# A change to a kernel

A Trainium2 kernel in raw Bass. Each change is traced through the code before it is run; then its result is given, and at the end why.

## The inputs

From the reference program:

~~~python
kernel_name = 'mk_cond_resid_d2_seqx_r2_b3b03e'
~~~

The reference program's inputs, by name, type and shape:

~~~text
x: float32 [8, 512, 512]
fside_BxSxS_0: float32 [8, 512, 512]
itok_B_18_1004: int32 [8]
itok_B_0_7: int32 [8]
L0_cond_Wq: float32 [512, 512]
L0_cond_bq: float32 [512]
L0_cond_Wk: float32 [512, 512]
L0_cond_bk: float32 [512]
L0_cond_Wv: float32 [512, 512]
L0_cond_bv: float32 [512]
L0_cond_Wo: float32 [512, 512]
L0_cond_bo: float32 [512]
L0_cond_b_prev: float32 [1, 1, 512]
L0_cond_b_self: float32 [1, 1, 512]
L1_cond_W1: float32 [512, 2048]
L1_cond_b1: float32 [2048]
L1_cond_W2: float32 [2048, 384]
L1_cond_b2: float32 [384]
L1_cond_We: float32 [8, 2048, 128]
L1_cond_be: float32 [8, 128]
~~~

## The kernel

This version passes the check below. Parts that the changes do not touch are left out, as marked.

~~~python
import concourse.bass as bass
from concourse import mybir
from contextlib import ExitStack
F32 = mybir.dt.float32
F32R = mybir.dt.float32r
I32 = mybir.dt.int32
ALU = mybir.AluOpType
ACT = mybir.ActivationFunctionType
AX = mybir.AxisListType
MASKED = -(2.0 ** 100)
DMA = 16
def cond_resid_program(nc, x, seq2, prev_len, expert, Wq, bq, Wk, bk, Wv, bv, Wo, bo, b_prev, b_self,
                       W1, b1, W2, b2, We, be, out):
    B, S, D = x.shape
    P = 128
    C = D // P
    DH = 32
    HG = P // DH
    H = D // DH
    HID = W1.shape[1]
    KH = HID // P
    CS = W2.shape[1] // P
    SCALE = float(DH) ** -0.5
    TILES = HG * C
    PAIR = TILES // 2
    SUMS = HG * (C - 1)
    KM = 3 * DH + 1
    KS = KM + 2
    QUAD = 32
    assert (S, D, C, HG, H, KH, CS) == (512, 512, 4, 4, 16, 16, 3) and We.shape[2] == P
    attn_dram = nc.dram_tensor("attn_scratch", (B, C, P, S), F32, kind="Internal").ap()
    resid_dram = nc.dram_tensor("resid_scratch", (B, C, P, S), F32, kind="Internal").ap()
    own_dram = nc.dram_tensor("own_scratch", (2, C, DH, P), F32, kind="Internal").ap()
    den_dram = nc.dram_tensor("den_scratch", (C, DH, P), F32, kind="Internal").ap()
    mask_dram = nc.dram_tensor("mask_scratch", (B, 2, S), F32, kind="Internal").ap()
    keep = ExitStack()
    def sem(name):
        return keep.enter_context(nc.semaphore(name))
# ... lines 39 to 43 left out
    with keep:
        ps_score = [keep.enter_context(nc.psum_tensor(f"ps_score{i}", [P, 512], F32)) for i in range(2)]
        ps_max = [keep.enter_context(nc.psum_tensor(f"ps_max{i}", [P, 512], F32)) for i in range(3)]
        ps_num = keep.enter_context(nc.psum_tensor("ps_num", [P, 512], F32))
        ps_proj = [keep.enter_context(nc.psum_tensor(f"ps_proj{i}", [P, 512], F32)) for i in range(2)]
        def sb(name, shape, dt=F32):
            return keep.enter_context(nc.sbuf_tensor(name, shape, dt))
        ident = sb("ident", [P, P], F32R)
        bias_1 = sb("bias_1", [P, KH])
        bias_2 = sb("bias_2", [P, C])
        bv_col = sb("bv_col", [P, C])
        warm = sb("warm", [P, C])
        bo_col = sb("bo_col", [P, C])
        ids = sb("ids", [1, B], I32)
        one = ExitStack()
        def sb1(name, shape, dt=F32):
            return one.enter_context(nc.sbuf_tensor(name, shape, dt))
        w_hi = sb1("w_hi", [P, 3, C, D], F32R)
        w_lo = sb1("w_lo", [P, 3, C, D], F32R)
        in_hi = sb1("in_hi", [P, 2, C, S], F32R)
        in_lo = sb1("in_lo", [P, 2, C, S], F32R)
        parts = sb1("parts", [P, 4, S], F32R)
        k_lo, k_hi, q_hi, q_lo = (parts[:, n, :] for n in range(4))
        stacks = sb1("stacks", [P, 2, HG, 2, S], F32R)
        k_st, q_st = stacks[:, :, :, 0], stacks[:, :, :, 1]
        p_f = sb1("p_f", [P, TILES, S])
        before = one.enter_context(ExitStack())
        ident_f = before.enter_context(nc.sbuf_tensor("ident_f", [P, P], F32))
        len_i = before.enter_context(nc.sbuf_tensor("len_i", [B, 1], I32))
        len_f = before.enter_context(nc.sbuf_tensor("len_f", [B, 1], F32))
        pos_i = before.enter_context(nc.sbuf_tensor("pos_i", [B, S], I32))
        pos_f = before.enter_context(nc.sbuf_tensor("pos_f", [B, S], F32))
        mask = before.enter_context(nc.sbuf_tensor("mask", [B, S], F32))
        w_raw = before.enter_context(nc.sbuf_tensor("w_raw", [P, 3, C, D], F32))
        before.close()
        v_st = sb1("v_st", [P, C, S])
        p_sum = sb1("p_sum", [P, HG, S])
        v2 = sb1("v2", [P, 4, S])
        num = sb1("num", [P, 2, S])
        spread = sb1("spread", [P, 2, S])
        own_rows, over_den_rows = spread[:, 0], spread[:, 1]
        raw = sb1("raw", [P, 4, S])
        turned = sb1("turned", [P, 4, S])
        q_f = sb1("q_f", [P, S])
        qk_f = sb1("qk_f", [P, S])
        own_s0 = sb1("own_s0", [P, P])
        m_neg = sb1("m_neg", [P, P], F32R)
        less_hi = sb1("less_hi", [P, 1])
        m_col = sb1("m_col", [P, C, DH])
        sum_heads = sb1("sum_heads", [P, DH])
        ones = sb1("ones", [P, DH + HG - 1])
        bias = sb1("bias", [P, 3, C])
        b_in = sb1("b_in", [P, C, 2])
        b_qk = sb1("b_qk", [P, 2, C])
        own_s1 = sb1("own_s1", [P, P])
        den = sb1("den", [P, P])
        own_s = (own_s0, own_s1)
        one.close()
        two = ExitStack()
        def sb2(name, shape, dt=F32):
            return two.enter_context(nc.sbuf_tensor(name, shape, dt))
# ... lines 105 to 107 left out
        passing = two.enter_context(ExitStack())
        passing.enter_context(nc.sbuf_tensor("under_apart", [P, C - 1, HID], F32))
        apart = passing.enter_context(nc.sbuf_tensor("apart", [P, C, S], F32))
# ... lines 111 to 115 left out
        ending = two.enter_context(ExitStack())
        end_z = ending.enter_context(nc.sbuf_tensor("end_z", [P, C, S], F32))
        end_z_t = ending.enter_context(nc.sbuf_tensor("end_z_t", [P, C, S], F32))
# ... lines 119 to 128 left out
        staged = two.enter_context(ExitStack())
        w2_raw = staged.enter_context(nc.sbuf_tensor("w2_raw", [P, 2, 2, CS * P], F32))
# ... lines 131 to 141 left out
        bias_landed = sem("bias_landed")
        len_landed = sem("len_landed")
        mask_made = sem("mask_made")
        mask_landed = sem("mask_landed")
        masked = [[sem(f"masked{r}_{n}") for n in range(HG // 2)] for r in range(2)]
        consts_made = sem("consts_made")
        w_hi_made = sem("w_hi_made")
        w_lo_made = sem("w_lo_made")
        bias_mm = sem("bias_mm")
        bias_made = sem("bias_made")
        zeros_made = sem("zeros_made")
# ... lines 153 to 158 left out
        v_mm = sem("v_mm")
        q_f_made, q_hi_made, q_lo_made = sem("q_f_made"), sem("q_hi_made"), sem("q_lo_made")
        k_hi_made, k_lo_made = sem("k_hi_made"), sem("k_lo_made")
        v2_made = sem("v2_made")
        qk_f_made = sem("qk_f_made")
        v_made = sem("v_made")
        stacked = [[sem(f"stacked{r}_{j}") for j in range(HG)] for r in range(2)]
# ... lines 166 to 170 left out
        m_rows = sem("m_rows")
# ... lines 172 to 208 left out
        block = keep.enter_context(nc.Block())
# ... lines 210 to 223 left out
        def tiles_of_max(i):
            ends = (2, 4, 5, 7, 8, 10, 11, 13, 14, 15, TILES)
# ... lines 226 to 234 left out
        w2_row = {1: 2, 3: 3, 5: 4, 7: 5, 10: 6, 11: 7}
        first_y_at = {(3, 5): 0, (3, 8): 1, (3, 11): 2, (3, 14): 3}
        turn_x_at = {(3, 1): 0, (3, 2): 1, (3, 3): 2, (3, 4): 3}
        out_project_at = {(3, 3): 0, (3, 6): 1, (3, 9): 2, (3, 12): 3}
        def wide_source(n):
            if n < C:
                return Wo[P * n:P * (n + 1), :]
            k, at = (n - C) % C, (n - C) // C
            return W1[P * k:P * (k + 1), S * at:S * (at + 1)]
        def wide_parts(n):
            if n < C:
                return wo_hi[:, n], wo_lo[:, n]
            k, at = (n - C) % C, (n - C) // C
            return w1_hi[:, k, S * at:S * (at + 1)], w1_lo[:, k, S * at:S * (at + 1)]
        W2S = KH // 2
        def thirds_of(g, i, first):
            plain = (0, 1, 2, 4, 5, 7, 8, 9, 11, 12, 13, 14)
            slots = ((6, 6, 7, 7, 8, 9, 10, 11, 12, 12, 13, 14), plain, (0, 1, 2, 5, 6, 7, 8, 9, 11, 12, 13, 14), plain)[g]
            return [n for n, at in enumerate(plain if first else slots) if at == i]
        def value_thirds_of(i):
            return [n for n, at in enumerate((0, 0, 1, 1, 2, 2, 3, 3, 4, 4, 5, 5)) if at == i]
        v_out_at = {2: 0, 3: 1, 5: 2, 6: 3}
        def k_at(g, first):
            return 8 if g == 0 and not first else 4
# ... lines 259 to 265 stand in the diff
        def batches(eng, run):
            run(0, True, False)
            with eng.Fori(1, B - 1) as b:
                run(b, False, False)
            run(B - 1, False, True)
        m_s = ps_max[0][:, P:2 * P]
        ps_own = ps_max[2][:, 0:P]
        ps_den = ps_max[1][:, 0:P]
        ps_den_end = ps_score[0][:, 0:P]
        ps_hid = (ps_num, ps_max[2])
        first_x = tuple(turned[:, c] for c in range(C))
        def wide_buffer(n):
            return raw[:, n % 4] if n < EARLY else raw[:, (n - EARLY) % 3]
        first_o = ps_proj + ps_max[0:2]
        ps_out = ps_score + ps_max[0:2]
        first_a = (a_raw[:, 0], a_raw[:, 1], x_t[:, :], apart[:, 0])
        first_r = (x_raw[:, :], apart[:, 1], apart[:, 2], apart[:, 3])
        end_whole = (a_raw[:, 0], a_raw[:, 1], x_raw[:, :], x_t[:, :])
        @block.sync
        def _(sp):
            def column(dst, src, landed):
                sp.dma_start(dst, src.rearrange("(c p) -> p c", p=P), allow_slow_non_contiguous=True).then_inc(landed, DMA)
            def weights(n):
                sp.dma_start(w_raw[:, n], (Wq, Wk, Wv)[n].rearrange("(c p) n -> p c n", p=P)).then_inc(w_landed[n], DMA)
            def load(b, j):
                k = 8 * b + j
                src = x if j < C else seq2
                wait(sp, turn_made, k - 3)
                for q in range(P // QUAD):
                    sp.dma_start(raw[QUAD * q:QUAD * (q + 1), j % 4].rearrange("p (tb f) -> p tb f", f=QUAD),
                                 blocks(src, b, j % C, q)).then_inc(in_landed[j % 4], DMA)
            def stack_pair(b, c, n):
                G, r = C * b + c, c % 2
                if n == 0:
                    wait(sp, q_lo_made, G + 1)
                    wait(sp, k_lo_made, G + 1)
                if c < 2:
                    wait(sp, score_mm, TILES * (G - 2) + place_of(C - 1, 2 * n + 1) + 1)
                    sp.dma_start(f(k_st[KM - 1:KM, r, 2 * n:2 * n + 2]), mask_dram[bass.ds(b, 1)]).then_inc(masked[r][n], DMA)
                for j in (2 * n, 2 * n + 1):
                    wait(sp, score_mm, TILES * (G - 2) + place_of(C - 1, j) + 1)
                    rows = slice(DH * j, DH * (j + 1))
                    for part, pair in enumerate((parts[rows, 1:3], parts[rows, 0:3:2], parts[rows, 1:4:2])):
                        sp.dma_start(f(stacks[DH * part:DH * (part + 1), r, j]), f(pair)).then_inc(stacked[r][j], DMA)
            def maxima(b, c, tiles):
                G, r = C * b + c, c % 2
                sp.wait_ge(m_lo_made, G + 1)
                for t in tiles:
                    sp.dma_start(f(q_st[KM:KM + 2, r, :, P * t:P * (t + 1)]),
                                 f(m_neg[DH * t:DH * t + 2 * HG, :])).then_inc(m_landed[r], DMA)
            def own_weights(b, c):
                G = C * b + c
                sp.wait_ge(ow_stored, DMA * (G + 1))
                for j in range(HG):
                    sp.dma_start(own_rows[DH * j:DH * (j + 1), :].rearrange("k (t q) -> k t q", t=C),
                                 own_dram[c % 2, :, j].partition_broadcast(DH)).then_inc(ow_landed, DMA)
            def store_over_den():
                sp.wait_ge(rden_made, C * B)
                sp.wait_ge(over_den_landed, HG * DMA * (C * B - 1))
                sp.dma_start(den_dram.rearrange("t k q -> (t k) q"), den[:, :]).then_inc(den_stored, DMA)
            def spread_over_den():
                for j in range(HG):
                    sp.dma_start(over_den_rows[DH * j:DH * (j + 1), :].rearrange("k (t q) -> k t q", t=C),
                                 den_dram[:, j].partition_broadcast(DH)).then_inc(over_den_landed, DMA)
# ... lines 330 to 342 left out
            def attended(b, c):
                wait(sp, a_lo_made, C * b + c - 1)
                wait(sp, sum_z_made, C * (b - 1))
                sp.dma_start(a_raw[:, c % 2], attn_dram[bass.ds(b, 1), c].rearrange("o p s -> (o p) s")).then_inc(a_landed[c % 2], DMA)
            def first_attended():
                for j in range(HG):
                    sp.wait_ge(stacked[1][j], stack_count(B - 1, C - 1))
                for r in range(2):
                    sp.wait_ge(attn_stored[r], 2 * DMA)
                sp.wait_ge(v2_mm, C * B)
                for c in range(C):
                    sp.dma_start(first_a[c], attn_dram[0, c]).then_inc(a_landed[c % 2], DMA)
            def first_residual(c):
                for q in range(P // QUAD):
                    sp.dma_start(first_r[c][QUAD * q:QUAD * (q + 1), :].rearrange("p (tb f) -> p tb f", f=QUAD),
                                 blocks(x, 0, c, q)).then_inc(x_landed, DMA)
            def residual(b, c):
                wait(sp, x_made, C * b + c)
                for q in range(P // QUAD):
                    sp.dma_start(x_raw[QUAD * q:QUAD * (q + 1), :].rearrange("p (tb f) -> p tb f", f=QUAD),
                                 blocks(x, b, c, q)).then_inc(x_landed, DMA)
            weights(1)
            sp.dma_start(len_i[:, :], prev_len.rearrange("(b o) -> b o", o=1)).then_inc(len_landed, DMA)
            column(b_in[:, :, 0], b_prev.rearrange("a o d -> (a o d)"), b_in_landed[0])
# ... lines 367 to 378 stand in the diff
            sp.wait_ge(mask_landed, 2 * DMA)
            sp.wait_ge(ones_made[0], 1)
            for n in range(HG // 2):
                stack_pair(0, 0, n)
            sp.wait_ge(ones_made[1], 1)
            for n in range(HG // 2):
                stack_pair(0, 1, n)
            maxima(0, 0, range(C))
            own_weights(0, 0)
            for dst, src in ((bv_col[:, :], bv), (bo_col[:, :], bo), (bias_1[:, :], b1), (bias_2[:, 0:CS], b2)):
                sp.dma_start(dst, src.rearrange("(c p) -> p c", p=P), allow_slow_non_contiguous=True).then_inc(small_landed, DMA)
            sp.dma_start(ids[:, :], expert.rearrange("(o b) -> o b", o=1)).then_inc(ids_landed, DMA)
            def batch(b, first, last):
                for g in range(C):
                    more = not (last and g >= 2)
                    if g < 2 and not last:
                        for j in range(C * g, C * (g + 1)):
                            load(b + 1, j)
                    if last and g == 1:
                        for n in range(4):
                            wide(n)
                    if last and g == 2:
                        first_attended()
                        for c in range(C):
                            wide(C + c)
                            first_residual(c)
                    bound = not (last and g == C - 1)
# ... lines 406 to 527 left out
        def _(pool):
# ... lines 529 to 536 left out
            def own_value(b, c):
                G = C * b + c
                pool.wait_ge(ow_landed, HG * DMA * (G + 1))
                pool.wait_ge(v2_made, G + 1)
                pool.tensor_tensor(v2[:, c], v2[:, c], own_rows, ALU.mult).then_inc(ov_made, 1)
            def add_probabilities(b, g, n):
                G, (t, j) = C * b + g, added(n)
                i = place_of(t, j)
                pool.wait_ge(p_made, TILES * G + i + 1)
# ... lines 546 to 562 left out
            pool.wait_ge(w_lo_made, 3 * C)
            pool.wait_ge(bias_mm, 2)
            pool.wait_ge(mask_landed, 2 * DMA)
            pool.memset(ones[:, :], 0.0).then_inc(den_ones_made, 1)
            pool.wait_ge(den_ones_made, 1)
            pool.memset(ones[:, HG - 1:DH + HG - 1:HG], 1.0).then_inc(den_ones_made, 1)
# ... lines 569 to 595 left out
        def _(act):
            def weights_high(n):
                act.wait_ge(w_landed[n], DMA)
                for c in range(C):
                    act.copy(w_hi[:, n, c], w_raw[:, n, c]).then_inc(w_hi_made, 1)
            def in_high(b, j):
                k = 2 * C * b + j
                act.wait_ge(turn_made, k + 1)
                wait(act, k_mm if j < C else v2_mm, C * b)
                act.copy(in_hi[:, 1 - j // C, j % C], turned[:, j % 4]).then_inc(in_hi_made, 1)
# ... lines 606 to 613 left out
            def k_out(b, c):
                act.wait_ge(k_mm, C * b + c + 1)
                pb, pc = after(b, c, -1)
                for j in range(HG):
# ... lines 618 to 625 left out
            def v_out(b, t):
                act.wait_ge(v_mm, C * b + t + 1)
                wait(act, av_mm, C * C * b)
                act.copy(v_st[:, t], ps_proj[1 - t % 2][:, :]).then_inc(v_made, 1)
            def own_row(b, c):
                G = C * b + c
                act.wait_ge(own_mm, G + 1)
                wait(act, ow_stored, DMA * (G - 1))
                wait(act, den_made, G - 1)
                act.copy(own_s[c % 2][:, :], ps_own).then_inc(own_made, 1)
            def maxima(b, c, tiles):
                G, r = C * b + c, c % 2
                act.wait_ge(m_lo_made, G + 1)
                for t in tiles:
                    act.dma_start(f(q_st[KM:KM + 2, r, :, P * t:P * (t + 1)]),
                                  f(m_neg[DH * t:DH * t + 2 * HG, :])).then_inc(m_landed[r], DMA)
            def own_weight(b, c):
                G = C * b + c
                act.wait_ge(own_less_made, G + 1)
                wait(act, ov_made, G)
                act.activation(own_s[c % 2][:, :], own_s[c % 2][:, :], ACT.Exp, scale=SCALE).then_inc(ow_made, 1)
                wait(act, ow_landed, HG * DMA * (G - 1))
                act.wait_ge(ow_made, G + 1)
                act.dma_start(own_dram[c % 2].rearrange("t k q -> (t k) q"), own_s[c % 2][:, :]).then_inc(ow_stored, DMA)
            def store_over_den(b, c):
                G = C * b + c
                act.wait_ge(rden_made, G + 1)
                wait(act, over_den_landed, HG * DMA * G)
                act.dma_start(den_dram.rearrange("t k q -> (t k) q"), den[:, :]).then_inc(den_stored, DMA)
            def over_den(b, c):
                act.wait_ge(den_stored, DMA * (C * b + c + 1))
                for j in range(HG):
                    act.dma_start(over_den_rows[DH * j:DH * (j + 1), :].rearrange("k (t q) -> k t q", t=C),
                                 den_dram[:, j].partition_broadcast(DH)).then_inc(over_den_landed, DMA)
            def probabilities(b, g, i, whole_sums):
                G, (t, j) = C * b + g, tile_at(i)
                act.wait_ge(score_mm, TILES * G + i + 1)
                wait(act, av_mm, C * (G - 1) + t + 1)
                if whole_sums:
                    wait(act, sum_made, sums_of(G - 1, max(t, 1), j))
                else:
                    act.wait_ge(den_mm, G)
                act.activation(p_f[:, i], ps_score[i % 2][:, :], ACT.Exp, scale=SCALE).then_inc(p_made, 1)
            def wide_high(n):
                if n < EARLY:
                    act.wait_ge(wide_landed[n % 4], DMA * (n // 4 + 1))
                else:
                    act.wait_ge(late_landed[(n - EARLY) % 3], DMA * ((n - EARLY) // 3 + 1))
                if n == 0:
                    act.wait_ge(v2_mm, C * B)
                act.copy(wide_parts(n)[0], wide_buffer(n)).then_inc(wide_hi_made, 1)
            def attended_high(b, c, first=False):
                act.wait_ge(a_landed[c % 2], DMA * 2 if first else DMA * (2 * b + c // 2 + 1))
                wait(act, o_mm, C * b)
                a = first_a[c] if first else a_raw[:, c % 2]
                act.activation(a_hi[:, c], a, ACT.Identity, bias=bv_col[:, c:c + 1]).then_inc(a_hi_made, 1)
# ... lines 682 to 705 stand in the diff
                    project = not (last and g >= 2)
                    maximum = not (last and g == C - 1)
                    if last and g == C - 1:
                        act.wait_ge(small_landed, 4 * DMA)
                        act.wait_ge(score_mm, TILES * (C * B - 1))
                        for c in range(C):
                            attended_high(0, c, True)
                    for i in range(TILES):
                        if i == 12 and maximum:
                            own_row(*nxt)
                        if i == 15 and maximum:
                            own_weight(*nxt)
                        probabilities(b, g, i, not (last and g == C - 1 and i >= PAIR))
                        if i == 13 and maximum:
                            maxima(*nxt, range(2, C))
                        if i == 3 and not (first and g < 2):
                            over_den(*after(b, g, -2))
                        if i == 15 and not (first and g == 0):
                            store_over_den(*after(b, g, -1))
                        if i == 0 and maximum and not (first and g == 0):
                            v2_out(*nxt)
                        if g == 0 and not first and i in v_out_at:
                            v_out(b, v_out_at[i])
                        if not last:
                            for j in in_hi_at.get((g, i), ()):
                                in_high(b + 1, j)
                        if i == k_at(g, first) and project:
                            k_out(*nxt2)
                        if i == q_at(g, first) and project:
# ... lines 735 to 798 left out
                    if m == (6 if first else 4):
                        expert_high(b, 3)
                    for n in wide_row.get(m, ()) if first else ():
                        wide_high(n)
                    if not last and m in (6, 10, 14):
                        expert_high(b + 1, m // 4 - 1)
                    if not last and 3 <= m < 3 + C:
                        attended_high(b + 1, m - 3)
                    if not last and m == KH - 2:
                        y_high(b + 1, 0)
                if not last:
                    for c in range(1, C):
                        y_high(b + 1, c)
                    for c in range(2):
                        result(b, c)
                else:
                    for c in range(C):
                        end_result(c, (2, 3))
            batches(act, rows)
        @block.vector
        def _(dve):
            dve.memset(sum_heads[:, :], 0.0).then_inc(zeros_made, 1)
            dve.memset(f(stacks[KM - 1:KS, 0]), 1.0).then_inc(ones_made[0], 1)
            dve.wait_ge(zeros_made, 1)
# ... lines 823 to 828 stand in the diff
            dve.tensor_copy(ident[:, :], ident_f[:, :]).then_inc(zeros_made, 1)
# ... lines 830 to 836 stand in the diff
                    dve.wait_ge(w_hi_made, C * done + c + 1)
                    dve.tensor_tensor(w_lo[:, n, c], w_raw[:, n, c], f(w_hi[:, n, c]), ALU.subtract).then_inc(w_lo_made, 1)
            def turn(b, j):
                k = 2 * C * b + j
                dve.wait_ge(in_landed[j % 4], (P // QUAD) * DMA * (2 * b + j // 4 + 1))
                wait(dve, in_lo_made, k - 3)
                dve.transpose(turned[:, j % 4], raw[:, j % 4]).then_inc(turn_made, 1)
            def q_low(b, c):
                dve.wait_ge(q_hi_made, C * b + c + 1)
                dve.tensor_tensor(q_lo[:, :], q_f[:, :], f(q_hi[:, :]), ALU.subtract).then_inc(q_lo_made, 1)
            def k_low(b, c):
                dve.wait_ge(k_hi_made, C * b + c + 1)
                dve.scalar_tensor_tensor(out=k_lo[:, :], in0=ps_proj[1][:, :], scalar=bias[:, 1, c:c + 1],
                                         in1=f(k_hi[:, :]), op0=ALU.add, op1=ALU.subtract).then_inc(k_lo_made, 1)
            def qk(b, c):
                G = C * b + c
                dve.wait_ge(k2_mm, G + 1)
                dve.wait_ge(q_hi_made, G + 1)
                wait(dve, own_mm, G)
                dve.scalar_tensor_tensor(out=qk_f[:, :], in0=ps_proj[1][:, :], scalar=bias[:, 2, c:c + 1],
                                         in1=q_f[:, :], op0=ALU.add, op1=ALU.mult).then_inc(qk_f_made, 1)
            def maximum(b, c, n):
                G = C * b + c
                dve.wait_ge(max_mm, TILES * G + n + 1)
                if n == 0:
                    wait(dve, turn_mm, G)
                dve.tensor_reduce(m_col[:, n % C, n // C:n // C + 1], ps_max[n % 3][:, :], AX.X,
                                  ALU.max).then_inc(max_made, 1)
# ... lines 865 to 872 stand in the diff
                dve.wait_ge(turn_mm, G + 1)
                dve.tensor_tensor(m_s, ps_max[0][:, 0:P], own_s[c % 2][:, :], ALU.max).then_inc(m_s_made, 1)
            def m_parts(b, c):
                G = C * b + c
                dve.wait_ge(m_s_made, G + 1)
                pb, pc = after(b, c, -1)
                wait(dve, m_landed[pc % 2], C * DMA * (2 * pb + pc // 2 + 1))
                dve.tensor_scalar(m_neg[:, :], m_s, -1.0, None, ALU.mult).then_inc(m_hi_made, 1)
                dve.wait_ge(m_hi_made, G + 1)
                dve.scalar_tensor_tensor(out=m_neg[:, :], in0=f(m_neg[:, :]), scalar=less_hi[:, 0:1], in1=m_s,
                                         op0=ALU.mult, op1=ALU.subtract).then_inc(m_lo_made, 1)
            def own_less_max(b, c):
                dve.wait_ge(m_s_made, C * b + c + 1)
                dve.tensor_tensor(own_s[c % 2][:, :], own_s[c % 2][:, :], m_s, ALU.subtract).then_inc(own_less_made, 1)
            def numerator(b, g):
                G = C * b + g
                dve.wait_ge(ov_made, G + 1)
                dve.wait_ge(av_mm, C * (G + 1))
                wait(dve, attn_stored[g % 2], DMA * (2 * b + g // 2))
                dve.tensor_tensor(num[:, g % 2], ps_num[:, :], v2[:, g], ALU.add).then_inc(num_made, 1)
            def denominator(b, g, ps=ps_den):
                G = C * b + g
                dve.wait_ge(ow_made, G + 1)
                dve.wait_ge(den_mm, G + 1)
# ... lines 897 to 911 left out
                                         op0=ALU.add, op1=ALU.subtract).then_inc(a_lo_made, 1)
            def turn_x(b, c):
                n = C * b + c
                dve.wait_ge(x_landed, (P // QUAD) * DMA * (n + 1))
                wait(dve, y_f_made, n)
                dve.transpose(x_t[:, :], x_raw[:, :]).then_inc(x_made, 1)
            def turn_first_x(c):
                if c == 0:
                    dve.wait_ge(x_landed, (P // QUAD) * DMA * C)
                    dve.wait_ge(in_lo_made, 2 * C * B)
                dve.transpose(first_x[c], first_r[c]).then_inc(x_made, 1)
            def normalize(b, g):
                G, r = C * b + g, g % 2
                dve.wait_ge(over_den_landed, HG * DMA * (G + 1))
                dve.wait_ge(num_made, G + 1)
                dve.tensor_tensor(num[:, r], num[:, r], over_den_rows, ALU.mult).then_inc(attn_made, 1)
            def bias_sums(w):
                cols = ps_hid[w][:, 0:2 * C].rearrange("p (c s) -> p c s", s=2)
                for n, s in ((0, 1),) if w == 0 else ((1, 0), (2, 1)):
                    last = dve.tensor_tensor(bias[:, n, :], cols[:, :, s], b_qk[:, w, :], ALU.add)
                last.then_inc(bias_made, 1)
            weights_low(1, 0)
            for j in range(C):
                turn(0, j)
# ... lines 936 to 962 stand in the diff
                    project = not (last and g >= 2)
                    bound = not (last and g == C - 1)
                    started = not (first and g == 0)
                    if last and g == C - 1:
                        dve.wait_ge(small_landed, 4 * DMA)
                        for c in range(C):
                            attended_low(0, c, True)
                    for i in range(TILES):
                        if bound:
                            for n in tiles_of_max(i):
                                maximum(*nxt, n)
                        if i == 10 and bound:
                            maxima_rows(*nxt)
                        if not last:
                            for j in turn_at.get((g, i), ()):
                                turn(b + 1, j)
                        if i == k_at(g, first) + 1 and project:
                            k_low(*nxt2)
                        if i == q_at(g, first) + 1 and project:
                            q_low(*nxt2)
                        if i == 6 and started:
                            numerator(*after(b, g, -1))
                        if i == 11 and started:
                            denominator(*after(b, g, -1))
# ... lines 987 to 994 left out
                        if i == 14 and project:
                            qk(*nxt2)
# ... lines 997 to 1117 left out
        def _(pe):
# ... lines 1119 to 1122 left out
            def bias_products(w):
                for n in range(2):
                    pe.wait_ge(b_in_landed[n], DMA)
                pe.wait_ge(w_landed[w], DMA)
                for c in range(C):
                    at = 2 * c
                    for k in range(C):
                        mm = pe.matmul(ps_hid[w][:, at:at + 2], w_raw[:, w, k, P * c:P * (c + 1)], b_in[:, k, :],
                                       start=(k == 0), stop=(k == C - 1))
                mm.then_inc(bias_mm, 1)
# ... lines 1133 to 1137 left out
            def project(b, c, n, third):
                G = C * b + c
                ps = ps_proj[n % 2][:, :]
                w, s, done = ((0, 0, q_mm), (1, 1, k_mm), (2, 0, v2_mm), (1, 0, k2_mm))[n]
                if third == 0:
                    if n == 0:
                        pe.wait_ge(in_lo_made, 2 * C * (b + 1))
                        wait(pe, v2_made, G)
                        if c == 2:
                            pe.wait_ge(v_made, C * b + C)
                    if n == 1:
                        pe.wait_ge(in_lo_made, 2 * C * b + C)
                        wait(pe, qk_f_made, G)
                        if c == 2:
                            pe.wait_ge(v_made, C * b + C - 1)
                    if n == 2:
                        pe.wait_ge(q_hi_made, G + 1)
                    if n == 3:
                        pe.wait_ge(k_lo_made, G + 1)
                m = 0
                for k in range(C):
                    (l_hi, l_lo), (r_hi, r_lo) = weight(w, k, c), feature(s, k)
                    for left, right in ((l_hi, r_hi), (l_hi, r_lo), (l_lo, r_hi)):
                        if m // C == third:
                            mm = pe.matmul(ps, left, right, start=(m == 0), stop=(m == 3 * C - 1))
# ... lines 1163 to 1174 stand in the diff
                keys = slice(P * t, P * (t + 1))
                m = 0
                for k in range(C):
                    l_hi, l_lo = in_hi[:, 1, k, keys], in_lo[:, 1, k, keys]
                    r_hi, r_lo = w_hi[:, 2, k], w_lo[:, 2, k]
                    for left, right in ((l_hi, r_hi), (l_hi, r_lo), (l_lo, r_hi)):
                        if m // C == third:
                            mm = pe.matmul(ps, left, right, start=(m == 0), stop=(m == 3 * C - 1))
                        m += 1
                if third == 2:
                    mm.then_inc(v_mm, 1)
            def max_tile(b, c, n):
                G, r, j, t = C * b + c, c % 2, n // C, n % C
                if t == 0:
                    pe.wait_ge(stacked[r][j], stack_count(b, c))
                    pe.wait_ge(masked[r][j // 2], DMA * (b + 1))
                wait(pe, max_made, TILES * G + n - 2)
                if n == 0:
                    wait(pe, m_lo_made, G)
                    wait(pe, own_less_made, G)
                if n == 1:
                    wait(pe, den_made, G - 2)
                if n == 2:
                    wait(pe, own_made, G)
                pe.matmul(ps_max[n % 3][:, :], q_st[0:KM, r, j, P * t:P * (t + 1)], k_st[0:KM, r, j, :],
                          start=True, stop=True).then_inc(max_mm, 1)
            def own_scores(b, c):
                G = C * b + c
                pe.wait_ge(qk_f_made, G + 1)
                pe.wait_ge(max_made, TILES * (G + 1) - 1)
                for t in range(C):
                    mm = pe.matmul(ps_own[DH * t:DH * (t + 1), :], sum_heads[:, :], qk_f[:, P * t:P * (t + 1)],
                                   start=True, stop=True)
                mm.then_inc(own_mm, 1)
            def turn_max(b, c):
                pe.wait_ge(m_rows, C * b + c + 1)
                for t in range(C):
                    mm = pe.matmul(ps_max[0][DH * t:DH * (t + 1), 0:P], m_col[:, t, :], f(ident[:, :]),
                                   start=True, stop=True)
                mm.then_inc(turn_mm, 1)
            def score_tile(b, g, i):
                T, r, (t, j) = TILES * (C * b + g) + i, g % 2, tile_at(i)
# ... lines 1217 to 1221 left out
            def value_run(b, g):
                G = C * b + g
                if g == 0:
                    pe.wait_ge(v_made, C * (b + 1))
                wait(pe, num_made, G)
                for t in range(C):
                    for j in range(HG):
                        i, at = place_of(t, j), slice(DH * j, DH * (j + 1))
                        pe.wait_ge(p_made, TILES * G + i + 1)
                        mm = pe.matmul(ps_num[at, :], v_st[:, t, P * g + DH * j:P * g + DH * (j + 1)], p_f[:, i],
                                       start=(t == 0), stop=(t == C - 1))
                    mm.then_inc(av_mm, 1)
            def denominators(b, g):
                G = C * b + g
                pe.wait_ge(sum_made, SUMS * (G + 1))
                pe.wait_ge(max_made, TILES * (G + 3) - 2)
                wait(pe, den_made, G)
                for j in range(HG):
                    one_at = ones[:, HG - 1 - j:HG - 1 - j + DH]
                    for t in range(C):
                        mm = pe.matmul(ps_den[DH * t:DH * (t + 1), :], one_at, p_sum[:, j, P * t:P * (t + 1)],
                                       start=(j == 0), stop=(j == HG - 1))
                mm.then_inc(den_mm, 1)
            def denominators_apart(G, ps, summed):
                if summed:
                    pe.wait_ge(sum_made, sums_of(G, C - 1, summed - 1))
                    pe.wait_ge(den_made, G)
                for j in range(HG):
                    one_at = ones[:, HG - 1 - j:HG - 1 - j + DH]
                    keys = [p_sum[:, j]] if j < summed else [p_f[:, place_of(n, j)] for n in range(C)]
                    for n, p in enumerate(keys):
                        for t in range(C):
                            mm = pe.matmul(ps[DH * t:DH * (t + 1), :], one_at, p[:, P * t:P * (t + 1)],
                                           start=(j == 0 and n == 0), stop=(j == HG - 1 and n == C - 1))
# ... lines 1256 to 1275 stand in the diff
                pe.wait_ge(a_lo_made, C * (b + 1))
                at = slice(P * c, P * (c + 1))
                for k in range(C):
                    mm = three(out[c % len(out)][:, :], (wo_hi[:, k, at], wo_lo[:, k, at]), (a_hi[:, k], a_lo[:, k]),
                               k == 0, k == C - 1)
                mm.then_inc(o_mm, 1)
            def first_out_project(c):
                if c == 0:
                    pe.wait_ge(wide_lo_made, C)
                    pe.wait_ge(v2_made, C * B)
                    pe.wait_ge(qk_f_made, C * B)
                    pe.wait_ge(m_lo_made, C * B)
                    pe.wait_ge(own_less_made, C * B)
                if c == 3:
                    pe.wait_ge(den_made, C * B - 1)
                out_project(0, c, first_o)
            def batch(b, first, last):
                for g in range(C):
                    nxt, nxt2 = after(b, g, 1), after(b, g, 2)
                    more = not (last and g >= 2)
                    bound = not (last and g == C - 1)
                    for i in range(TILES):
                        score_tile(b, g, i)
                        if bound:
                            for n in tiles_of_max(i):
                                max_tile(*nxt, n)
                        if g == 0 and not first:
                            for n in value_thirds_of(i):
                                values(b, n // 3, n % 3)
                        for n in thirds_of(g, i, first) if more else ():
                            project(*nxt2, order[n // 3], n % 3)
# ... lines 1307 to 1401 left out
~~~

## The check

Each version is built for the chip and then run in the instruction-level simulator with its race detector on. The run must end, and the outputs must be finite and agree with the reference within bounds. A version can fail by a data race, a semaphore race, a deadlock, NaN or inf, wrong values, a read of memory that it has not written, or a refusal by the build. The simulator fills memory that was never written with NaN and refuses most reads of bytes that still belong to an earlier tile. The race detector takes semaphore waits and drains, with what follows from them, as order. Queue order serves between TensorE's matmuls and transposes, except in the row-tile case below; on another engine it does not order a compute instruction's write after an earlier compute instruction's read, whatever the distance. It also counts as data races, when nothing orders them, two engines on one PSUM bank and 32-partition quadrant, reads included; two matmuls from different row tiles of one tiling mode into one bank and quadrant; and two Pool instructions in which different Q7 cores both read or both write the same 16 partitions, the cores being counted from each operand's start partition. A wait on an engine's compute instruction covers its earlier compute instructions. Most reads of SBUF or PSUM bytes last written under another tensor's name are refused, padding included.

## Change 1, to the kernel above

~~~diff
--- before.py
+++ after.py
@@ -259,7 +259,7 @@
         def q_at(g, first):
             return 10 if g == 0 and not first else 8
         def first_max(t):
-            return range(TILES * t // (3 * C), TILES * (t + 1) // (3 * C))
+            return range(TILES * t // (2 * C + 1), TILES * (t + 1) // (2 * C + 1))
         def blocks(t, b, c, q):
             return t[bass.ds(b, 1)].rearrange("o (tb ti) f -> (o ti) tb f", ti=QUAD)[
                 :, :, c * P + QUAD * q:c * P + QUAD * (q + 1)]
@@ -367,12 +367,12 @@
             column(b_in[:, :, 1], b_self.rearrange("a o d -> (a o d)"), b_in_landed[1])
             for j in range(C):
                 load(0, j)
-            weights(0)
             column(b_qk[:, 0, :], bq, bias_landed)
             column(b_qk[:, 1, :], bk, bias_landed)
+            weights(2)
             for j in range(C, 2 * C):
                 load(0, j)
-            weights(2)
+            weights(0)
             sp.wait_ge(mask_made, 1)
             for n in range(2):
                 sp.dma_start(mask_dram[:, n], mask[:, :]).then_inc(mask_landed, DMA)
@@ -682,24 +682,21 @@
             weights_high(1)
             for j in range(C):
                 in_high(0, j)
-            weights_high(0)
-            for j in range(C, 2 * C):
-                in_high(0, j)
+            weights_high(2)
             act.wait_ge(bias_made, 1)
             k_out(0, 0)
+            for j in range(C):
+                in_high(0, C + j)
+                v_out(0, j)
+            weights_high(0)
             act.wait_ge(bias_made, 2)
             q_out(0, 0)
-            weights_high(2)
             v2_out(0, 0)
             k_out(0, 1)
             q_out(0, 1)
+            own_row(0, 0)
+            own_weight(0, 0)
             v2_out(0, 1)
-            own_row(0, 0)
-            v_out(0, 0)
-            v_out(0, 1)
-            v_out(0, 2)
-            own_weight(0, 0)
-            v_out(0, 3)
             def batch(b, first, last):
                 for g in range(C):
                     nxt, nxt2 = after(b, g, 1), after(b, g, 2)
@@ -823,6 +820,7 @@
             for j in range(HG):
                 rows = slice(DH * j, DH * (j + 1))
                 dve.memset(sum_heads[rows, j:DH:HG], 1.0).then_inc(zeros_made, 1)
+            dve.memset(m_col[:, :, 2 * HG:DH], 0.0).then_inc(zeros_made, 1)
             dve.wait_ge(consts_made, 3)
             dve.tensor_reduce(less_hi[:, :], ident_f[:, :].rearrange("p (t k) -> p t k", k=DH)[:, :, HG:2 * HG],
                               AX.XY, ALU.add, negate=True).then_inc(zeros_made, 1)
@@ -830,7 +828,7 @@
             dve.wait_ge(len_landed, DMA)
             dve.tensor_copy(len_f[:, :], len_i[:, :]).then_inc(zeros_made, 1)
             dve.tensor_copy(pos_f[:, :], pos_i[:, :]).then_inc(zeros_made, 1)
-            dve.wait_ge(zeros_made, 1 + HG + 4)
+            dve.wait_ge(zeros_made, 1 + HG + 5)
             dve.tensor_scalar(mask[:, :], pos_f[:, :], len_f[:, 0:1], MASKED, ALU.is_ge, ALU.mult).then_inc(mask_made, 1)
             def weights_low(n, done):
                 for c in range(C):
@@ -865,8 +863,7 @@
             def maxima_rows(b, c):
                 G = C * b + c
                 dve.wait_ge(max_made, TILES * (G + 1))
-                dve.tensor_copy(m_col[:, :, HG:DH].rearrange("p t (n j) -> p t n j", j=HG),
-                                m_col[:, :, 0:HG].unsqueeze(2).to_broadcast([P, C, DH // HG - 1, HG])).then_inc(m_rows, 1)
+                dve.tensor_reduce(m_col[:, :, HG:2 * HG], m_col[:, :, 0:HG].unsqueeze(3), AX.X, ALU.max).then_inc(m_rows, 1)
             def own_max(b, c):
                 G = C * b + c
                 dve.wait_ge(own_made, G + 1)
@@ -936,27 +933,27 @@
             dve.wait_ge(bias_landed, 2 * DMA)
             dve.wait_ge(bias_mm, 1)
             bias_sums(1)
-            weights_low(0, 1)
+            weights_low(2, 1)
+            k_low(0, 0)
             for j in range(C, 2 * C):
                 turn(0, j)
+            weights_low(0, 2)
             dve.wait_ge(bias_mm, 2)
             bias_sums(0)
-            k_low(0, 0)
             q_low(0, 0)
             qk(0, 0)
-            weights_low(2, 2)
-            for t in range(3 * C):
+            for t in range(2 * C + 1):
                 for n in first_max(t):
                     maximum(0, 0, n)
-                if t == 4:
+                if t == 3:
                     k_low(0, 1)
-                if t == 8:
+                if t == 6:
                     q_low(0, 1)
             maxima_rows(0, 0)
-            qk(0, 1)
             own_max(0, 0)
             m_parts(0, 0)
             own_less_max(0, 0)
+            qk(0, 1)
             def batch(b, first, last):
                 for g in range(C):
                     nxt, nxt2 = after(b, g, 1), after(b, g, 2)
@@ -1163,12 +1160,12 @@
                         m += 1
                 if third == 2:
                     mm.then_inc(done, 1)
-            def values(b, t, third):
+            def values(b, t, third, first=False):
                 ps = ps_proj[1 - t % 2][:, :]
                 if third == 0:
-                    if t == 0:
+                    if t == 0 and not first:
                         wait(pe, qk_f_made, C * b + 2)
-                    if t == 1:
+                    if t == 1 and not first:
                         wait(pe, v2_made, C * b + 2)
                     if t >= 2:
                         pe.wait_ge(v_made, C * b + t - 1)
@@ -1256,20 +1253,27 @@
                 mm.then_inc(den_mm, 1)
             order = (1, 0, 3, 2)
             bias_products(1)
-            for n, splits in zip(order, (1, 2, 2, 3)):
-                if n == 0:
-                    bias_products(0)
-                pe.wait_ge(w_lo_made, C * splits)
+            pe.wait_ge(w_lo_made, C)
+            for third in range(3):
+                project(0, 0, 1, third)
+            pe.wait_ge(w_lo_made, 2 * C)
+            pe.wait_ge(k_lo_made, 1)
+            for n in range(3 * C):
+                values(0, n // 3, n % 3, True)
+            bias_products(0)
+            pe.wait_ge(w_lo_made, 3 * C)
+            pe.wait_ge(v_made, C)
+            for n in (0, 3, 2):
                 for third in range(3):
                     project(0, 0, n, third)
-            for t in range(3 * C):
+            for t in range(2 * C + 1):
                 project(0, 1, order[t // 3], t % 3)
                 for n in first_max(t):
                     max_tile(0, 0, n)
             own_scores(0, 0)
             turn_max(0, 0)
-            for t in range(3 * C):
-                values(0, t // 3, t % 3)
+            for third in range(3):
+                project(0, 1, order[3], third)
             pe.wait_ge(den_ones_made, 2)
             def out_project(b, c, out=ps_proj):
                 n = C * b + c
~~~

### Trace

1. Diff inventory.
- `first_max`: divisor 12 becomes 9, so 16 max tiles go over 9 steps.
- SP: `weights(2)` moves before the second four loads, and `weights(0)` goes after them. Touches `w_raw`, `w_landed`.
- ACT prologue: order of weights becomes 1, 2, 0; the four `v_out(0, j)` move up, before `weights_high(0)`. Touches `v_st`, `v_made`, `ps_proj`, `own_s`.
- DVE: new memset of `m_col[:, :, 8:32]`; the wait becomes 1+HG+5.
- `maxima_rows`: broadcast copy becomes a reduce into columns 4:8.
- DVE prologue: `weights_low(2, 1)`, `weights_low(0, 2)`, `k_low` earlier, `qk(0, 1)` later.
- PE: `values` gets `first`; the prologue runs K, values, bias_products(0), then Q, K2, V2.

2. `zeros_made`. Increments: 1 (sum_heads) + 4 + 1 (m_col) + 1 (less_hi) + 1 (ident) + 2 (len_f, pos_f) = 10, and the wait asks 1+4+5 = 10. The memset is thus complete before any `m_rows` increment. This count holds.

3. Do rows 8..31 being zero change results? `turn_max` turns each `m_col[:, t, :]` into 32 rows: 0..3 maxima, 4..7 copies, 8..31 zeros. `less_hi` is -1 only on rows 4..7, so rows 0..3 of `m_neg` hold the high part and 4..7 the remainder; the DMA takes `DH * t:DH * t + 2 * HG`, exactly 8 rows. `own_dram[c % 2, :, j]` and `den_dram[:, j]` use k = j in 0..3. In rows 8..31, m_s = max(0, own), so own - m_s is at most 0 and its exp does not overflow. The values that are used are unchanged.

4. Is the reduce legal? Input `[P, C, HG, 1]` over X gives `[P, C, HG]`, matching the output; columns 0:4 and 4:8 are disjoint. Its `max_made` wait covers all 16 maxima. Legal by shape.

5. `first_max` over t = 0..8: ranges end at 16*(t+1)//9 = 1, 3, 5, 7, 8, 10, 12, 14, 16. All 16 tiles occur once, and PE and DVE share the function. `k_low(0, 1)` at t = 3 needs K of c = 1, PE steps 0..2; `q_low` at t = 6 needs steps 3..5. In PE order both precede the tiles that follow them.

6. Weight counts. ACT makes high parts 1, 2, 0; DVE makes low parts as (1,0), (2,1), (0,2), waiting `w_hi_made` 1..4, 5..8, 9..12. PE waits 4, 8, 12 in the same order. Values use w 2 and the previous half `in_hi[:, 1]`, loaded as j = 0..3. Consistent.

7. Does the new order deadlock? `load(0, 7)` waits `turn_made` 4, met by turns 0..3. DVE then takes `k_low(0, 0)`, which needs K's product and ACT's `k_out(0, 0)`; the latter needs `bias_made` 1, raised before. ACT's `in_high(0, 4)` needs `turn_made` 5, which follows. `values` for t = 2 waits `v_made` 1, raised after `in_high(0, 4)` by `v_out(0, 0)`. No cycle appears in printed lines; the low input parts are made in left-out lines.

8. The moved writes: who else holds the bytes of `v_st`? `before.close()` precedes `v_st = sb1(...)`, so `v_st` starts where `ident_f` started. Offsets from there, per partition: `ident_f` 0..512, `len_i` and `len_f` 4 bytes each, `pos_i`, `pos_f`, `mask` 2048 each, then `w_raw` from 6664 without padding (about 6720 with each 4-byte tensor padded to 32). `w_raw[:, 0, 0]` spans 2048 bytes from there, about 6664..8712. `v_st[:, t]` spans 2048*t..2048*t+2048, so `v_st[:, 3]` is 6144..8192. It overlaps `mask` and 1472 or more bytes of `w_raw[:, 0, 0]`. `v_st[:, 2]`, 4096..6144, overlaps `mask` as well.

9. What orders `v_out(0, 3)` against `w_raw[:, 0]`? ACT waits `v_mm` 4. PE reached that through `w_lo_made` 8 (weights 1 and 2 only), `k_lo_made` 1 and `v_made`. The DMA `weights(0)` raises `w_landed[0]`, and its waiters are `weights_high(0)`, later on ACT, and `bias_products(0)`, later on PE. Nothing printed before `v_out(0, 3)` waits it. So the DMA write of `w_raw[:, 0]` and ACT's write of `v_st[:, 3]` are unordered. The Trainium skill's DMA page (DMA: Bandwidth & Descriptors) states that the completion semaphore is the ordering a DMA gives; here it is unused. Earlier SP loads landing prove nothing about this later DMA.

10. Was it closed before? The old `v_out(0, 3)` stood after `weights_high(0)`, and its values product came after PE had waited `w_lo_made` 12 and had done `bias_products(0)`, so all readers of `w_raw` were finished. The move removes that ordering.

11. The same question for `mask`: `sp.dma_start(mask_dram[:, n], mask[:, :])` is issued after `weights(0)`. Before, PE's max tiles waited `masked`, hence `mask_landed`, ahead of the values. Now `v_out(0, 2)` (partitions 0..B-1, bytes 4616 up) has no such wait. A second unordered pair, a DMA read against an ACT write.

12. Further consequence: `weights_high(0)`, `weights_low(0, 2)` and `bias_products(0)` read `w_raw[:, 0, 0]` after `v_out(0, 3)` wrote those bytes. If the DMA landed first, they read bytes last written under `v_st`, which is refused. If it landed afterwards, `v_st` would be damaged instead. Either way the unordered writes come earlier in the program than the reads.

13. PSUM: values t = 0 uses `ps_proj[1]`, which K used; `k_lo_made` 1 closes that. t = 1 uses `ps_proj[0]`, untouched so far. `pe.wait_ge(v_made, C)` covers the return to `ps_proj`. `own_weight(0, 0)` before `v2_out(0, 1)` needs own_less, and DVE reaches it before `qk(0, 1)`; no cycle.

14. Weighing: arithmetic, counts and the new reduce hold. The overlay of `v_st` on `mask` and `w_raw[:, 0]` fails on every schedule, since no wait orders the moved writes. The expected first report is a data race on SBUF; the refused read of foreign bytes is the runner-up, met at later instructions.

Verdict before the run: it fails with a data race (chance of passing: 4 in 100).

### Result

The version failed with a data race.

~~~text
RaceCondition: Single-core race (core 0)
WRITE(v_st) without proper synchronization with prior op READ(mask) that updates mask_landed to 32, but this WRITE only waited on mask_landed >= 0. The prior op is SDMA packets on HWDGE queue of SP (qSPDynamicHW) engines 0,1,2,3,4,5,6,7 (#41 on engine 0).
Prior Instruction I-98 :  SP DMACopy out=[dt.float32@mask_scratch_set+512:[[1024, 8], [1, 512]]] in=[dt.float32@mask_set:[[512, 8], [1, 512]]] queue=qSPDynamicHW mode=Copy oob_is_err=True cce_op=AluOpType.bypass single_packet=False ant_dge_precooked=True  update:S[mask_landed]+=16
Current Instruction I-2200 : ACT TensorCopy wait:S[v_mm]>=3 out=[dt.float32@v_st_set+1024:[[2048, 128], [1, 512]]] in=[dt.float32@ps_proj1_set:[[512, 128], [1, 512]]]  update:S[v_made]++1
~~~

## Trying a fix

Step 11 found the reported pair: I-2200 (`v_mm` 3, offset 1024) is `v_out(0, 2)`, I-98 the `mask` read raising `mask_landed` to 32; step 9 found its twin on `w_raw[:, 0]`. Repair: underlay `v_st` with weight 1, already consumed; the early values stay.

~~~diff
--- before.py
+++ after.py
@@ -69,4 +69,5 @@
         p_f = sb1("p_f", [P, TILES, S])
         before = one.enter_context(ExitStack())
+        w_raw = before.enter_context(nc.sbuf_tensor("w_raw", [P, 3, C, D], F32))
         ident_f = before.enter_context(nc.sbuf_tensor("ident_f", [P, P], F32))
         len_i = before.enter_context(nc.sbuf_tensor("len_i", [B, 1], I32))
@@ -75,5 +76,4 @@
         pos_f = before.enter_context(nc.sbuf_tensor("pos_f", [B, S], F32))
         mask = before.enter_context(nc.sbuf_tensor("mask", [B, S], F32))
-        w_raw = before.enter_context(nc.sbuf_tensor("w_raw", [P, 3, C, D], F32))
         before.close()
         v_st = sb1("v_st", [P, C, S])
@@ -287,5 +287,5 @@
                 sp.dma_start(dst, src.rearrange("(c p) -> p c", p=P), allow_slow_non_contiguous=True).then_inc(landed, DMA)
             def weights(n):
-                sp.dma_start(w_raw[:, n], (Wq, Wk, Wv)[n].rearrange("(c p) n -> p c n", p=P)).then_inc(w_landed[n], DMA)
+                sp.dma_start(w_raw[:, (n + 2) % 3], (Wq, Wk, Wv)[n].rearrange("(c p) n -> p c n", p=P)).then_inc(w_landed[n], DMA)
             def load(b, j):
                 k = 8 * b + j
@@ -598,5 +598,5 @@
                 act.wait_ge(w_landed[n], DMA)
                 for c in range(C):
-                    act.copy(w_hi[:, n, c], w_raw[:, n, c]).then_inc(w_hi_made, 1)
+                    act.copy(w_hi[:, n, c], w_raw[:, (n + 2) % 3, c]).then_inc(w_hi_made, 1)
             def in_high(b, j):
                 k = 2 * C * b + j
@@ -834,5 +834,5 @@
                 for c in range(C):
                     dve.wait_ge(w_hi_made, C * done + c + 1)
-                    dve.tensor_tensor(w_lo[:, n, c], w_raw[:, n, c], f(w_hi[:, n, c]), ALU.subtract).then_inc(w_lo_made, 1)
+                    dve.tensor_tensor(w_lo[:, n, c], w_raw[:, (n + 2) % 3, c], f(w_hi[:, n, c]), ALU.subtract).then_inc(w_lo_made, 1)
             def turn(b, j):
                 k = 2 * C * b + j
@@ -1125,5 +1125,5 @@
                     at = 2 * c
                     for k in range(C):
-                        mm = pe.matmul(ps_hid[w][:, at:at + 2], w_raw[:, w, k, P * c:P * (c + 1)], b_in[:, k, :],
+                        mm = pe.matmul(ps_hid[w][:, at:at + 2], w_raw[:, (w + 2) % 3, k, P * c:P * (c + 1)], b_in[:, k, :],
                                        start=(k == 0), stop=(k == C - 1))
                 mm.then_inc(bias_mm, 1)
~~~

`v_st` now covers only weight 1, whose readers precede `v_mm` 1 through `w_lo_made` 8 and PE order. Weight 0 lies under `v2`, likely written after `v2_mm`; `mask` ends under `spread`, whose first DMA follows SP's `mask_landed` wait. The total and the later layout stay. Remaining risks are a left-out `w_raw` access by the old index, an early left-out write, or a second hidden fault; they weigh less than the closed orders. Chance of passing: 80 in 100.

The patched version passed the check.

The pass confirms that moving `w_raw` lets the early `v_out` calls stand; on a chip it was not run. The patch cures both pairs by placement: it adds no wait, gives up no part of the change and keeps the total. "Likely written after `v2_mm`" guessed at left-out lines; the run shows no fault there, but does not show which wait orders those writes.

## Why change 1 failed

The rule comes from the message and agrees with the skill's DMA page: the completion semaphore is the ordering a DMA gives, so a write over freed tensors needs a path from their DMA and compute accesses. In the first kernel the values product followed `max_tile`, whose `masked` wait implies SP's `mask_landed` wait.

A chip could be harmed (not run). The mask store may read values instead of the mask, and `v_out(0, 3)` may spoil weights that `weights_high(0)` has yet to read or, where the load lands later, lose its own values.

The trace in hindsight. Steps 8 and 11 decided it: the byte map, then the `mask` store with no wait before `v_out(0, 2)`. Step 9 led with `w_raw`; that second fault is not in the message, and the patched version removes it by laying `v_st` over weight 1.

Step 12 is false in part: "`bias_products(0)` read `w_raw[:, 0, 0]` after `v_out(0, 3)` wrote". PE reaches `pe.wait_ge(v_made, C)` only after `bias_products(0)`, so that read and the write are unordered; `weights_high(0)` does follow the write in ACT's program order, and `weights_low(0, 2)` waits for `weights_high(0)`.

The padding doubt in step 8 does not matter to the patched version: `w_raw` now comes first, so its offsets from the start of `v_st` no longer depend on how the small tensors are padded. Step 7 left the low input parts to left-out lines.

To carry over. When a write into a buffer laid over freed tensors is moved earlier, work out the byte ranges and check that the write's waits, directly or through a chain, cover every DMA and compute access, reads and writes alike, to those bytes of the tensors beneath.
